# Second layer: the Vector engine's and Scalar engine's per-batch order of work rearranged (leaky sums, h2, next normalisation, code watch, sigmoids)

A Trainium2 kernel in raw Bass, reviewed for correctness before it was run.

## The reference

~~~python
import numpy as np
import jax
import jax.numpy as jnp
def _softmax(x, axis=-1):
    return jax.nn.softmax(x, axis=axis)
def _gelu(x):
    return jax.nn.gelu(x, approximate=True)
def _silu(x):
    return jax.nn.silu(x)
def _sigmoid(x):
    return jax.nn.sigmoid(x)
def _layernorm(x, axis=-1, eps=1e-05):
    m = jnp.mean(x, axis=axis, keepdims=True)
    v = jnp.var(x, axis=axis, keepdims=True)
    return (x - m) / jnp.sqrt(v + eps)
def _scatter_add(tgt, idx, src, axis=0):
    return tgt.at[idx].add(src)
def _segment_sum(src, seg, n):
    return jax.ops.segment_sum(src, seg, n)
kernel_name = 'mk_adj_preln_d2_adj_r2_98bc9c'
def setup_inputs(seed: int=0):
    np.random.seed(seed)
    _w = jnp.asarray
    def _rec_inputs():
        import jax
        import jax.numpy as jnp
        _gk = jax.random.key(seed)
        x = -0.0002928 + 1 * jax.random.normal(jax.random.fold_in(_gk, 1), (16, 512, 128), jnp.float32)
        _w = (1.0 + jnp.arange(512, dtype=jnp.float32)) ** (-0.5)
        _w = _w / _w.mean()
        _pij = jnp.clip(0.0078125 * _w[:, None] * _w[None, :], 0.0, 1.0)
        _a = jax.random.uniform(jax.random.fold_in(_gk, 2), (16, 512, 512)) < _pij
        adj = _a.astype(jnp.int32)
        return (x, adj)
    x, adj = _rec_inputs()
    def _L0_gnn_setup():
        import jax, jax.numpy as jnp
        import numpy as np
        ALPHA = 0.2
        NEG_BIG = -9000000000000000.0
        key = jax.random.key(seed)
        k1, k2, k3, k4 = jax.random.split(key, 4)
        bs, N, Fin, Fout = (4, 2048, 128, 128)
        inp = jax.random.normal(k1, (bs, N, Fin), dtype=jnp.float32)
        adj = jax.random.randint(k2, (bs, N, N), 0, 2, dtype=jnp.int32)
        W = jax.random.normal(k3, (Fin, Fout), dtype=jnp.float32) * (1.414 / np.sqrt(Fin))
        a = jax.random.normal(k4, (2 * Fout, 1), dtype=jnp.float32) * 0.1
        return {'input': inp, 'adj': adj, 'W': W, 'a': a}
    _L0_gnn_all = _L0_gnn_setup()
    _L0_gnn_in = {k: v for k, v in _L0_gnn_all.items() if k in ('W', 'a')}
    del _L0_gnn_all
    def _L1_gnn_setup():
        import jax, jax.numpy as jnp
        import numpy as np
        B, S, D = (64, 256, 128)
        def _leaky(x):
            return jnp.where(x >= 0, x, 0.2 * x)
        key = jax.random.key(seed)
        k = jax.random.split(key, 6)
        stdv = 1.0 / np.sqrt(D)
        return {'hidden': jax.random.normal(k[0], (B, S, D), dtype=jnp.float32), 'adj': jax.random.randint(k[1], (B, S, S), 0, 5, dtype=jnp.int32), 'a0': jax.random.uniform(k[2], (D, 1), jnp.float32, -stdv, stdv), 'a1': jax.random.uniform(k[3], (D, 1), jnp.float32, -stdv, stdv), 'a2': jax.random.uniform(k[4], (D, 1), jnp.float32, -stdv, stdv), 'a3': jax.random.uniform(k[5], (D, 1), jnp.float32, -stdv, stdv), 'bias': jnp.zeros((D,), dtype=jnp.float32)}
    _L1_gnn_all = _L1_gnn_setup()
    _L1_gnn_in = {k: v for k, v in _L1_gnn_all.items() if k in ('a0', 'a1', 'a2', 'a3', 'bias')}
    del _L1_gnn_all
    return {'x': x, 'adj': adj, 'L0_gnn_W': _L0_gnn_in['W'], 'L0_gnn_a': _L0_gnn_in['a'], 'L1_gnn_a0': _L1_gnn_in['a0'], 'L1_gnn_a1': _L1_gnn_in['a1'], 'L1_gnn_a2': _L1_gnn_in['a2'], 'L1_gnn_a3': _L1_gnn_in['a3'], 'L1_gnn_bias': _L1_gnn_in['bias']}
def reference(x, adj, L0_gnn_W, L0_gnn_a, L1_gnn_a0, L1_gnn_a1, L1_gnn_a2, L1_gnn_a3, L1_gnn_bias):
    import jax
    import jax.numpy as jnp
    def _L0_gnn_ref(input, adj, W, a):
        import jax, jax.numpy as jnp
        import numpy as np
        ALPHA = 0.2
        NEG_BIG = -9000000000000000.0
        h = jnp.matmul(input, W)
        Fout = W.shape[1]
        a1 = a[:Fout, 0]
        a2 = a[Fout:, 0]
        f1 = jnp.einsum('bnf,f->bn', h, a1)
        f2 = jnp.einsum('bnf,f->bn', h, a2)
        e = jax.nn.leaky_relu(f1[:, :, None] + f2[:, None, :], negative_slope=ALPHA)
        logits = jnp.where(adj > 0, e, NEG_BIG)
        attention = jax.nn.softmax(logits, axis=1)
        h_prime = jnp.matmul(attention, h)
        return jax.nn.elu(h_prime)
    def _L1_gnn_ref(hidden, adj, a0, a1, a2, a3, bias):
        import jax, jax.numpy as jnp
        import numpy as np
        B, S, D = (64, 256, 128)
        def _leaky(x):
            return jnp.where(x >= 0, x, 0.2 * x)
        h = hidden
        def e_of(a):
            return _leaky(jnp.einsum('bid,bjd->bij', h * a[:, 0], h))
        e0, e1, e2, e3 = (e_of(a0), e_of(a1), e_of(a2), e_of(a3))
        neg_inf = jnp.float32(-jnp.finfo(e0.dtype).max)
        alpha = jnp.where(adj == 1, e0, neg_inf)
        alpha = jnp.where(adj == 2, e1, alpha)
        alpha = jnp.where(adj == 3, e2, alpha)
        alpha = jnp.where(adj == 4, e3, alpha)
        alpha = jax.nn.sigmoid(alpha)
        return jnp.einsum('bij,bjd->bid', alpha, h) + bias
    h = jnp.maximum(_layernorm(x, axis=-1), 0.0)
    x = x + _L0_gnn_ref(h, adj, L0_gnn_W, L0_gnn_a)
    h = jnp.maximum(_layernorm(x, axis=-1), 0.0)
    x = x + _L1_gnn_ref(h, adj, L1_gnn_a0, L1_gnn_a1, L1_gnn_a2, L1_gnn_a3, L1_gnn_bias)
    return x
_drawn_inputs = setup_inputs
def setup_inputs(seed=0):
    import zlib
    import numpy as np
    out = dict(_drawn_inputs(seed))
    spreads = {'L1_gnn_bias': (0.0, 0.1)}
    factors = {}
    for name, (base, spread) in spreads.items():
        noise = np.random.default_rng([zlib.crc32(name.encode()), seed]).standard_normal(out[name].shape)
        drawn = base * np.exp(spread * noise) if base else spread * noise
        out[name] = jnp.asarray(drawn.astype(out[name].dtype))
    for name, factor in factors.items():
        out[name] = (out[name] * factor).astype(out[name].dtype)
    return out
~~~

## The kernel before

This version passed the check below.

~~~python
from contextlib import ExitStack
import concourse.bass as bass
from concourse import mybir
P = 128
ALU = mybir.AluOpType
ACT = mybir.ActivationFunctionType
F32 = mybir.dt.float32
BF16 = mybir.dt.bfloat16
I32 = mybir.dt.int32
F32R = mybir.dt.float32r
AX = mybir.AxisListType
SLOPE = 0.2
EPS = 1e-5
BIG = float(2 ** 55)
def at_least(value):
    return max(value, 0) if isinstance(value, int) else value
class Batch:
    def __init__(self, i, k):
        self.inside = i is not None
        self.n = k if i is None else 2 * i + k
        self.q = k % 2
        self.half = k // 2 if i is None else i + k // 2
def build(nc, x, adj, W, a, a0, a1, a2, a3, bias, out):
    B, N, D = x.shape
    C = N // P
    STAT = 6
    assert N == 4 * P and D == P and B % 2 == 0
    x_rows = x.rearrange("b (p c) d -> p b c d", c=C)
    adj_rows = adj.rearrange("b (p c) j -> p b c j", c=C)
    out_rows = out.rearrange("b (p c) d -> p b c d", c=C)
    with ExitStack() as ctx:
        def sb(name, shape, dt=F32):
            return ctx.enter_context(nc.sbuf_tensor(name, shape, dt))
        def sem(name):
            return ctx.enter_context(nc.semaphore(name))
        rows = sb("rows", [P, B, C, D])
        codes = sb("codes", [P, B, C, N], BF16)
        excess = sb("excess", [P, B])
        W_wide = sb("W_wide", [P, D + 1])
        WT = sb("WT", [P, P])
        a_cols = sb("a_cols", [P, 2])
        wa1_twice = sb("wa1_twice", [P, 64])
        ones = sb("ones", [P, 1])
        ones_r = sb("ones_r", [64, P], F32R)
        gate = sb("gate", [P, 4])
        bias_col = sb("bias_col", [P, 1])
        ident = sb("ident", [P, P])
        ident_bf = sb("ident_bf", [P, P], BF16)
        minus_one = sb("minus_one", [P, 1])
        minus_half = sb("minus_half", [P, C])
        odd = sb("odd", [P, 1])
        flag = sb("flag", [1, 1], I32)
        stats = sb("stats", [P, C, STAT])
        mean_var = sb("mean_var", [P, 2, C, 2])
        var_eps = sb("var_eps", [P, 2, C])
        rstd = sb("rstd", [P, 2, C])
        xn = sb("xn", [P, 2, C, D])
        pen = sb("pen", [P, 2, C, N], BF16)
        h2 = sb("h2", [P, 2, C, D])
        hT = sb("hT", [P, 2, N])
        ahT = sb("ahT", [P, 2, N])
        h_parts = sb("h_parts", [P, 2, 2, N], F32R)
        ah_parts = sb("ah_parts", [P, 2, 2, N], F32R)
        f1_parts = sb("f1_parts", [64, N], F32R)
        f2_x4 = sb("f2_x4", [P, C])
        top = sb("top", [P, C])
        neg_top = sb("neg_top", [P, C])
        total = sb("total", [P, C])
        inv_total = sb("inv_total", [P, C])
        logit = sb("logit", [P, 2, C, N])
        prob = sb("prob", [P, 2, C, N])
        hn = sb("hn", [P, C, D])
        oexp = sb("oexp", [P, N])
        orelu = sb("orelu", [P, N])
        u = sb("u", [P, N])
        y = sb("y", [P, N])
        res = sb("res", [P, 2, C, D])
        ps = ctx.enter_context(nc.psum_tensor("ps", [P, 8, 512], F32))
        S_BANK, H_BANK, T_BANK, F_BANK, O_BANK, H3_BANK, OT_BANK = 0, 2, 4, 5, 6, 7, 7
        psT, psF, psO, psOT = (ps[:, n, :] for n in (T_BANK, F_BANK, O_BANK, OT_BANK))
        psT_rows, psOT_rows = (t.rearrange("p (c d) -> p c d", c=C) for t in (psT, psOT))
        H_WIDE = D + 1
        assert (C - 1) * H_WIDE <= 512 and 2 * H_WIDE <= 512
        def h_most(b):
            return ps[:, H_BANK + b.q, 0:(C - 1) * H_WIDE].rearrange("p (c e) -> p c e", c=C - 1)
        def h_last(b):
            return ps[:, H3_BANK, b.q * H_WIDE:(b.q + 1) * H_WIDE]
        dve_tick, pool_tick, sp_tick, act_tick = (sem(n) for n in ("dve_tick", "pool_tick", "sp_tick", "act_tick"))
        params_in = sem("params_in")
        consts = sem("consts")
        wa1_clear = sem("wa1_clear")
        WT_ps = sem("WT_ps")
        WT_sb = sem("WT_sb")
        wa_ps = sem("wa_ps")
        wide_sb = sem("wide_sb")
        x_in = [sem(f"x_in{q}") for q in range(2)]
        adj_in = [sem(f"adj_in{q}") for q in range(2)]
        bn0, mv0, ve0, rstd0, xn0 = (sem(n) for n in ("bn0", "mv0", "ve0", "rstd0", "xn0"))
        xT0, hT0, f1_ps, f1_high, f1_sb, f2_sb, h_ps = (sem(n) for n in (
            "xT0", "hT0", "f1_ps", "f1_high", "f1_sb", "f2_sb", "h_ps"))
        pen0 = sem("pen0")
        s_ps, relu0, leaky0, top_sb = (sem(n) for n in ("s_ps", "relu0", "leaky0", "top_sb"))
        prob0, inv_sb, hn_sb = (sem(n) for n in ("prob0", "inv_sb", "hn_sb"))
        o_ps0, elu_parts, capped, u_sb, oT0, rows0 = (sem(n) for n in (
            "o_ps0", "elu_parts", "capped", "u_sb", "oT0", "rows0"))
        watched, odd_sb, flag_ps = sem("watched"), sem("odd_sb"), sem("flag_ps")
        bn1, mv1, ve1, rstd1, xn1, h2_sb, pen1 = (sem(n) for n in (
            "bn1", "mv1", "ve1", "rstd1", "xn1", "h2_sb", "pen1"))
        xT1, h_high, h_low, ahT1, ah_high, ah_low = (sem(n) for n in (
            "xT1", "h_high", "h_low", "ahT1", "ah_high", "ah_low"))
        e_ps, relu1, leaky1, prob1 = (sem(n) for n in ("e_ps", "relu1", "leaky1", "prob1"))
        o_ps1, y_sb, oT1, res_sb = (sem(n) for n in ("o_ps1", "y_sb", "oT1", "res_sb"))
        stored = [sem(f"stored{q}") for q in range(2)]
        flag_sb = sem("flag_sb")
        g_turn, g_adj, g_bn, g_mv, g_ve, g_rstd, g_xn, g_h2 = (sem(n) for n in (
            "g_turn", "g_adj", "g_bn", "g_mv", "g_ve", "g_rstd", "g_xn", "g_h2"))
        g_xT, g_hT, g_pen, g_ahT, g_e, g_relu, g_leaky, g_prob = (sem(n) for n in (
            "g_xT", "g_hT", "g_pen", "g_ahT", "g_e", "g_relu", "g_leaky", "g_prob"))
        g_o, g_y, g_oT, g_res, g_stored = (sem(n) for n in ("g_o", "g_y", "g_oT", "g_res", "g_stored"))
        g_codes, g_pens = codes[:, 0, :, :], [codes[:, 1 + k, :, :] for k in range(4)]
        block = ctx.enter_context(nc.Block())
        LEAD, TAIL = 2, 2
        FIRST, LAST = 4, B - LEAD
        def steps(eng, layer0, layer1, change):
            for t in range(-LEAD, FIRST):
                layer0(None, t)
            with eng.Fori(FIRST // 2, LAST // 2) as i:
                for s in range(2):
                    layer0(i, s)
            layer0(None, LAST)
            change()
            for t in range(1, FIRST):
                layer1(None, t)
            with eng.Fori(FIRST // 2, LAST // 2) as i:
                for s in range(2):
                    layer1(i, s)
            for t in range(LAST, B + TAIL):
                layer1(None, t)
        def is_start(b):
            return isinstance(b.n, int) and b.n < 2
        def ahead(i, t):
            return (0, Batch(i, t + LEAD)) if has(i, t + LEAD) else (1, Batch(None, t + LEAD - B))
        def ahead1(i, t):
            return has(i, t + LEAD) and not is_start(Batch(i, t + LEAD))
        def has(i, k):
            return i is not None or 0 <= k < B
        def back_rows(b):
            return psOT_rows if isinstance(b.n, int) and b.n >= B - 2 else psT_rows
        def batch_rows(n):
            return rows[:, n, :, :] if isinstance(n, int) else rows[:, bass.ds(n, 1), :, :].rearrange("p b c d -> p (b c) d")
        def batch_codes(n):
            return codes[:, n, :, :] if isinstance(n, int) else codes[:, bass.ds(n, 1), :, :].rearrange("p b c j -> p (b c) j")
        def dram_batch(t, n):
            return t[:, n, :, :] if isinstance(n, int) else t[:, bass.ds(n, 1), :, :].rearrange("p b c d -> p (b c) d")
        PARAMS = 8
        KINDS = 4
        @block.sync
        def _(sp):
            with nc.allow_non_contiguous_dma(reason="one number to a partition, once"):
                sp.dma_start(W_wide[:, 0:D], W).then_inc(params_in, 16)
                for k in range(2):
                    sp.dma_start(a_cols[:, k:k + 1], a[k * D:(k + 1) * D, :]).then_inc(params_in, 16)
                for k, g in enumerate((a0, a1, a2, a3)):
                    sp.dma_start(gate[:, k:k + 1], g).then_inc(params_in, 16)
                sp.dma_start(bias_col[:, :], bias.rearrange("(d o) -> d o", o=1)).then_inc(params_in, 16)
            def load_x(b):
                sp.dma_start(batch_rows(b.n), dram_batch(x_rows, b.n)).then_inc(x_in[b.q], 16)
            def store(b):
                sp.wait_ge(res_sb, b.n + 1)
                sp.sem_inc(sp_tick, 1)
                sp.dma_start(dram_batch(out_rows, b.n), res[:, b.q, :, :]).then_inc(stored[b.q], 16)
            for q in range(2):
                load_x(Batch(None, q))
            with sp.Fori(1, B // 2) as i:
                for q in range(2):
                    sp.wait_ge(x_in[q], 16 * i)
                    sp.sem_inc(sp_tick, 1)
                    load_x(Batch(i, q))
            for q in range(2):
                store(Batch(None, q))
            with sp.Fori(1, B // 2) as i:
                for q in range(2):
                    sp.wait_ge(stored[q], 16 * i)
                    sp.sem_inc(sp_tick, 1)
                    store(Batch(i, q))
            for q in range(2):
                sp.wait_ge(stored[q], 16 * (B // 2))
            sp.wait_ge(flag_sb, 1)
            with sp.If(sp.value_load(flag[0:1, 0:1], min_val=0, max_val=1) > 0):
                sp.sem_inc(g_turn, 1)
                with sp.Fori(0, B) as n:
                    sp.wait_ge(g_res, n + 1)
                    sp.sem_inc(sp_tick, 1)
                    sp.dma_start(dram_batch(out_rows, n), res[:, 0, :, :]).then_inc(g_stored, 16)
                    sp.wait_ge(g_stored, 16 * n + 16)
                    sp.sem_inc(g_turn, 1)
            sp.end_ifs()
        @block.gpsimd
        def _(pool):
            nc.gpsimd.memset(wa1_twice[:, :], 0.0).then_inc(wa1_clear, 1)
            nc.gpsimd.memset(ones[:, :], 1.0).then_inc(consts, 1)
            nc.gpsimd.memset(ones_r[:, :].bitcast(F32), 1.0).then_inc(consts, 1)
            nc.gpsimd.memset(minus_one[:, :], -1.0).then_inc(consts, 1)
            nc.gpsimd.memset(minus_half[:, :], -0.5).then_inc(consts, 1)
            nc.gpsimd.memset(ident[:, :], 0.0).then_inc(consts, 1)
            nc.gpsimd.memset(ident_bf[:, :], 0.0).then_inc(consts, 1)
            pool.wait_ge(consts, 6)
            for t in (ident, ident_bf):
                nc.gpsimd.affine_select(out=t[:, :], in_=t[:, :], compare_op=ALU.not_equal, fill=1.0, base=0,
                                        pattern=[[-1, P]], channel_multiplier=1).then_inc(consts, 1)
            def load_adj(b):
                pool.wait_ge(adj_in[b.q], 16 * b.half)
                pool.dma_start(batch_codes(b.n), dram_batch(adj_rows, b.n)).then_inc(adj_in[b.q], 16)
            def deviation(b, mv, ve, rs):
                pool.wait_ge(mv, b.n + 1)
                pool.sem_inc(pool_tick, 1)
                nc.gpsimd.tensor_scalar(var_eps[:, b.q, :], mean_var[:, b.q, :, 1], EPS, None,
                                        ALU.add).then_inc(ve, 1)
                pool.wait_ge(ve, b.n + 1)
                nc.gpsimd.tensor_tensor(rstd[:, b.q, :], var_eps[:, b.q, :], minus_half[:, :],
                                        ALU.pow).then_inc(rs, 1)
            def layer0(i, t):
                if has(i, t - 2):
                    b = Batch(i, t - 2)
                    pool.wait_ge(elu_parts, b.n + 1)
                    pool.wait_ge(oT0, b.n)
                    pool.sem_inc(pool_tick, 1)
                    nc.gpsimd.tensor_scalar(oexp[:, :], oexp[:, :], 1.0, None, ALU.min).then_inc(capped, 1)
                    pool.wait_ge(capped, b.n + 1)
                    nc.gpsimd.tensor_tensor(u[:, :], oexp[:, :], orelu[:, :], ALU.add).then_inc(u_sb, 1)
                if t < B:
                    layer, b = ahead(i, t)
                    if layer == 0:
                        load_adj(b)
                    deviation(b, (mv0, mv1)[layer], (ve0, ve1)[layer], (rstd0, rstd1)[layer])
            def layer1(i, t):
                if ahead1(i, t):
                    deviation(Batch(i, t + 2), mv1, ve1, rstd1)
                if has(i, t + 1):
                    b = Batch(i, t + 1)
                    pool.wait_ge(ahT1, b.n + 1)
                    pool.wait_ge(e_ps, at_least(2 * (b.n - 1)))
                    pool.sem_inc(pool_tick, 1)
                    nc.gpsimd.tensor_copy(ah_parts[:, b.q, 0, :], ahT[:, b.q, :]).then_inc(ah_high, 1)
                    pool.wait_ge(ah_high, b.n + 1)
                    nc.gpsimd.tensor_tensor(ah_parts[:, b.q, 1, :], ahT[:, b.q, :], ah_parts[:, b.q, 0, :].bitcast(F32),
                                            ALU.subtract).then_inc(ah_low, 1)
            def change():
                layer0(None, B - 1)
                layer0(None, B)
                layer1(None, -1)
                layer1(None, 0)
                layer0(None, B + 1)
            steps(pool, layer0, layer1, change)
            pool.wait_ge(flag_sb, 1)
            with pool.If(pool.value_load(flag[0:1, 0:1], min_val=0, max_val=1) > 0):
                with pool.Fori(0, B) as n:
                    pool.wait_ge(g_turn, n + 1)
                    pool.sem_inc(pool_tick, 1)
                    pool.dma_start(g_codes, dram_batch(adj_rows, n)).then_inc(g_adj, 16)
                    pool.wait_ge(g_mv, n + 1)
                    pool.sem_inc(pool_tick, 1)
                    nc.gpsimd.tensor_scalar(var_eps[:, 0, :], mean_var[:, 0, :, 1], EPS, None, ALU.add).then_inc(g_ve, 1)
                    pool.wait_ge(g_ve, n + 1)
                    nc.gpsimd.tensor_tensor(rstd[:, 0, :], var_eps[:, 0, :], minus_half[:, :], ALU.pow).then_inc(g_rstd, 1)
            pool.end_ifs()
        @block.vector
        def _(dve):
            def moments(layer, b):
                if layer == 0:
                    dve.wait_ge(x_in[b.q], 16 * (b.half + 1))
                else:
                    dve.wait_ge(rows0, b.n + 1)
                dve.wait_ge((mv0, mv1)[layer], b.n)
                if layer == 1 and is_start(b):
                    dve.wait_ge(mv0, B)
                dve.sem_inc(dve_tick, 1)
                for c in range(C):
                    last = nc.vector.bn_stats(stats[:, c, :], batch_rows(b.n)[:, c, :])
                last.then_inc((bn0, bn1)[layer], 1)
            def merge(layer, b):
                dve.wait_ge((xn0, xn1)[layer], at_least(b.n - 1))
                if layer == 1 and is_start(b):
                    dve.wait_ge(xn0, B)
                dve.wait_ge((bn0, bn1)[layer], b.n + 1)
                dve.sem_inc(dve_tick, 1)
                for c in range(C):
                    last = nc.vector.bn_aggr(mean_var[:, b.q, c, :], stats[:, c, :])
                last.then_inc((mv0, mv1)[layer], 1)
            def normalise(layer, b):
                dve.wait_ge((xT0, xT1)[layer], at_least(b.n - 1))
                if layer == 1:
                    dve.wait_ge(h2_sb, at_least(b.n - 1))
                    if is_start(b):
                        dve.wait_ge(xT0, B)
                dve.wait_ge((rstd0, rstd1)[layer], b.n + 1)
                for c in range(C):
                    last = nc.vector.tensor_scalar(xn[:, b.q, c, :], batch_rows(b.n)[:, c, :], mean_var[:, b.q, c, 0:1],
                                                   rstd[:, b.q, c:c + 1], ALU.subtract, ALU.mult)
                last.then_inc((xn0, xn1)[layer], 1)
            def penalty(b, compare, value, done):
                nc.vector.tensor_scalar(pen[:, b.q, :, :], batch_codes(b.n), value, -BIG, compare,
                                        ALU.mult).then_inc(done, 1)
            dve.wait_ge(WT_ps, 1)
            nc.vector.tensor_copy(WT[:, :], psT[:, 0:P]).then_inc(WT_sb, 1)
            dve.wait_ge(wa_ps, 1)
            for column in (0, 32):
                nc.vector.tensor_copy(wa1_twice[:, column:column + 1], psF[:, 0:1]).then_inc(wide_sb, 1)
            nc.vector.tensor_copy(W_wide[:, D:D + 1], psF[:, 1:2]).then_inc(wide_sb, 1)
            def scale_h(i, t):
                if has(i, t - 1):
                    b = Batch(i, t - 1)
                    dve.wait_ge(prob0, C * (b.n + 1))
                    nc.vector.reciprocal(inv_total[:, :], total[:, :]).then_inc(inv_sb, 1)
                    dve.wait_ge(inv_sb, b.n + 1)
                    dve.wait_ge(h_ps, b.n + 1)
                    dve.wait_ge(o_ps0, b.n)
                    nc.vector.tensor_tensor(hn[:, 0:C - 1, :], h_most(b)[:, :, 0:D],
                                            inv_total[:, 0:C - 1].unsqueeze(2).to_broadcast([P, C - 1, D]), ALU.mult)
                    nc.vector.tensor_scalar(hn[:, C - 1, :], h_last(b)[:, 0:D], inv_total[:, C - 1:C], None,
                                            ALU.mult).then_inc(hn_sb, 1)
            def finish0(i, t):
                if has(i, t - 2):
                    b = Batch(i, t - 2)
                    dve.wait_ge(oT0, b.n + 1)
                    nc.vector.scalar_tensor_tensor(batch_rows(b.n), back_rows(b), -1.0, batch_rows(b.n),
                                                   ALU.add, ALU.add).then_inc(rows0, 1)
            def layer0(i, t):
                scale_h(i, t)
                for c in range(C):
                    if has(i, t):
                        b = Batch(i, t)
                        if c == 0:
                            dve.wait_ge(prob0, C * b.n)
                        dve.wait_ge(relu0, C * b.n + c + 1)
                        dve.sem_inc(dve_tick, 1)
                        nc.vector.tensor_tensor_reduce(logit[:, b.q, c, :], ps[:, S_BANK + c % 2, :],
                                                       logit[:, b.q, c, :], -SLOPE, 3.0e38, ALU.add, ALU.min,
                                                       neg_top[:, c:c + 1]).then_inc(leaky0, 1)
                    if c == 1:
                        moments(*ahead(i, t))
                    if c == 2:
                        merge(*ahead(i, t))
                if has(i, t + 1):
                    b = Batch(i, t + 1)
                    dve.wait_ge(adj_in[b.q], 16 * (b.half + 1))
                    dve.wait_ge(s_ps, at_least(C * (b.n - 1)))
                    penalty(b, ALU.is_le, 0.0, pen0)
                    dve.wait_ge(f1_high, b.n + 1)
                    nc.vector.tensor_tensor(f1_parts[32:64, :], psF[32:64, :], f1_parts[32:64, :].bitcast(F32),
                                            ALU.subtract).then_inc(f1_sb, 1)
                normalise(*ahead(i, t))
                if has(i, t + 1):
                    b = Batch(i, t + 1)
                    dve.wait_ge(h_ps, b.n + 1)
                    dve.wait_ge(relu0, C * b.n)
                    nc.vector.tensor_scalar(f2_x4[:, 0:C - 1], h_most(b)[:, :, D], 4.0, None, ALU.mult)
                    nc.vector.tensor_scalar(f2_x4[:, C - 1:C], h_last(b)[:, D:D + 1], 4.0, None,
                                            ALU.mult).then_inc(f2_sb, 1)
                finish0(i, t)
            def layer1(i, t):
                if ahead1(i, t):
                    moments(1, Batch(i, t + 2))
                    merge(1, Batch(i, t + 2))
                if has(i, t + 1):
                    b = Batch(i, t + 1)
                    dve.wait_ge(h_high, b.n + 1)
                    dve.wait_ge(ah_low, at_least(b.n - 1))
                    nc.vector.tensor_scalar(ahT[:, b.q, :], psT, 0.0, gate[:, 0:1], ALU.max, ALU.mult).then_inc(ahT1, 1)
                    dve.wait_ge(e_ps, at_least(2 * (b.n - 1)))
                    nc.vector.scalar_tensor_tensor(h_parts[:, b.q, 1, :], psT, 0.0,
                                                   h_parts[:, b.q, 0, :].bitcast(F32), ALU.max,
                                                   ALU.subtract).then_inc(h_low, 1)
                for pair in range(2):
                    if has(i, t):
                        b = Batch(i, t)
                        two = slice(2 * pair, 2 * pair + 2)
                        dve.wait_ge(relu1, 2 * b.n + pair + 1)
                        nc.vector.tensor_tensor(logit[:, b.q, two, :], ps[:, S_BANK + 2 * pair:S_BANK + 2 * pair + 2, :],
                                                logit[:, b.q, two, :], ALU.add).then_inc(leaky1, 1)
                    if pair == 0 and has(i, t + 1):
                        b = Batch(i, t + 1)
                        if is_start(b):
                            dve.wait_ge(s_ps, C * B)
                        dve.wait_ge(adj_in[b.q], 16 * (b.half + 1))
                        penalty(b, ALU.not_equal, 1.0, pen1)
                    if pair == 0 and has(i, t):
                        b = Batch(i, t)
                        dve.wait_ge(xn1, b.n + 1)
                        dve.wait_ge(o_ps1, at_least(b.n - 1))
                        nc.vector.tensor_scalar(h2[:, b.q, :, :], xn[:, b.q, :, :], 0.0, None, ALU.max).then_inc(h2_sb, 1)
                if ahead1(i, t):
                    normalise(1, Batch(i, t + 2))
                if has(i, t - 2):
                    b = Batch(i, t - 2)
                    dve.wait_ge(oT1, b.n + 1)
                    dve.wait_ge(stored[b.q], 16 * b.half)
                    nc.vector.tensor_tensor(res[:, b.q, :, :], psOT_rows, batch_rows(b.n), ALU.add).then_inc(res_sb, 1)
            def change():
                layer0(None, B - 1)
                scale_h(None, B)
                layer1(None, -1)
                finish0(None, B)
                layer1(None, 0)
                finish0(None, B + 1)
            steps(dve, layer0, layer1, change)
            dve.wait_ge(watched, B)
            nc.vector.tensor_reduce(odd[:, :], excess[:, :], AX.X, ALU.max).then_inc(odd_sb, 1)
            dve.wait_ge(flag_ps, 1)
            nc.vector.tensor_scalar(flag[:, :], psF[0:1, 0:1], 0.0, None, ALU.is_gt).then_inc(flag_sb, 1)
            dve.wait_ge(flag_sb, 1)
            with dve.If(dve.value_load(flag[0:1, 0:1], min_val=0, max_val=1) > 0):
                with dve.Fori(0, B) as n:
                    dve.wait_ge(g_turn, n + 1)
                    for c in range(C):
                        last = nc.vector.bn_stats(stats[:, c, :], batch_rows(n)[:, c, :])
                    last.then_inc(g_bn, 1)
                    dve.wait_ge(g_bn, n + 1)
                    dve.sem_inc(dve_tick, 1)
                    for c in range(C):
                        last = nc.vector.bn_aggr(mean_var[:, 0, c, :], stats[:, c, :])
                    last.then_inc(g_mv, 1)
                    dve.wait_ge(g_rstd, n + 1)
                    for c in range(C):
                        last = nc.vector.tensor_scalar(xn[:, 0, c, :], batch_rows(n)[:, c, :], mean_var[:, 0, c, 0:1],
                                                       rstd[:, 0, c:c + 1], ALU.subtract, ALU.mult)
                    last.then_inc(g_xn, 1)
                    dve.wait_ge(g_xn, n + 1)
                    nc.vector.tensor_scalar(h2[:, 0, :, :], xn[:, 0, :, :], 0.0, None, ALU.max).then_inc(g_h2, 1)
                    dve.wait_ge(g_adj, 16 * n + 16)
                    for k in range(KINDS):
                        last = nc.vector.tensor_scalar(g_pens[k], g_codes, float(k + 1), -BIG, ALU.not_equal, ALU.mult)
                    last.then_inc(g_pen, 1)
                    dve.wait_ge(g_hT, n + 1)
                    for k in range(KINDS):
                        nc.vector.tensor_scalar(ahT[:, 0, :], psT, 0.0, gate[:, k:k + 1], ALU.max,
                                                ALU.mult).then_inc(g_ahT, 1)
                        dve.wait_ge(g_relu, KINDS * n + k + 1)
                        nc.vector.tensor_tensor(logit[:, 0, :, :], ps[:, S_BANK:S_BANK + C, :], logit[:, 0, :, :],
                                                ALU.add).then_inc(g_leaky, 1)
                    dve.wait_ge(g_oT, n + 1)
                    nc.vector.tensor_tensor(res[:, 0, :, :], psOT_rows, batch_rows(n), ALU.add).then_inc(g_res, 1)
            dve.end_ifs()
        @block.scalar
        def _(act):
            def exponentials(b, c):
                act.wait_ge(leaky0, C * b.n + c + 1)
                if c == 0:
                    act.wait_ge(hn_sb, b.n)
                    act.wait_ge(o_ps0, at_least(b.n - 1))
                nc.scalar.activation(prob[:, b.q, c, :], logit[:, b.q, c, :], ACT.Exp, bias=neg_top[:, c:c + 1],
                                     scale=-1.0, accum_out=total[:, c:c + 1]).then_inc(prob0, 1)
            def layer0(i, t):
                for c in range(C):
                    if has(i, t):
                        b = Batch(i, t)
                        if c == 0:
                            act.wait_ge(f2_sb, b.n + 1)
                            act.wait_ge(prob0, at_least(C * (b.n - 1)))
                        act.wait_ge(s_ps, C * b.n + c + 1)
                        nc.scalar.activation(logit[:, b.q, c, :], ps[:, S_BANK + c % 2, :], ACT.Relu,
                                             bias=f2_x4[:, c:c + 1], scale=4.0).then_inc(relu0, 1)
                    if c == 1 and has(i, t + 1):
                        b = Batch(i, t + 1)
                        act.wait_ge(xT0, b.n + 1)
                        act.wait_ge(h_ps, b.n)
                        nc.scalar.activation(hT[:, 0, :], psT, ACT.Relu).then_inc(hT0, 1)
                    if c == 1 and has(i, t):
                        exponentials(Batch(i, t), 0)
                if has(i, t + 1):
                    b = Batch(i, t + 1)
                    act.wait_ge(f1_ps, b.n + 1)
                    act.wait_ge(s_ps, C * b.n)
                    nc.scalar.activation(f1_parts[:, :], psF[0:64, :], ACT.Copy).then_inc(f1_high, 1)
                if has(i, t):
                    for c in range(1, C):
                        exponentials(Batch(i, t), c)
                if has(i, t - 1):
                    b = Batch(i, t - 1)
                    act.wait_ge(o_ps0, b.n + 1)
                    act.wait_ge(u_sb, b.n)
                    nc.scalar.activation(oexp[:, :], psO, ACT.Exp)
                    nc.scalar.activation(orelu[:, :], psO, ACT.Relu).then_inc(elu_parts, 1)
            def layer1(i, t):
                if has(i, t + 1):
                    b = Batch(i, t + 1)
                    act.wait_ge(xT1, b.n + 1)
                    act.wait_ge(e_ps, at_least(2 * (b.n - 1)))
                    nc.scalar.activation(h_parts[:, b.q, 0, :], psT, ACT.Relu).then_inc(h_high, 1)
                for pair in range(2):
                    if has(i, t):
                        b = Batch(i, t)
                        two = slice(2 * pair, 2 * pair + 2)
                        if is_start(b):
                            act.wait_ge(prob0, C * B)
                            act.wait_ge(o_ps0, B)
                        act.wait_ge(prob1, at_least(2 * (b.n - 2) + pair + 1))
                        act.wait_ge(e_ps, 2 * b.n + pair + 1)
                        nc.scalar.activation(logit[:, b.q, two, :], ps[:, S_BANK + 2 * pair:S_BANK + 2 * pair + 2, :],
                                             ACT.Relu, scale=4.0).then_inc(relu1, 1)
                    if has(i, t):
                        b = Batch(i, t)
                        if pair == 1:
                            act.wait_ge(pen1, b.n + 1)
                            act.sem_inc(act_tick, 1)
                            nc.scalar.activation(batch_codes(b.n), batch_codes(b.n), ACT.Relu, bias=minus_one[:, 0:1],
                                                 accum_out=excess[:, b.n:b.n + 1] if isinstance(b.n, int) else
                                                 excess[:, bass.ds(b.n, 1)]).then_inc(watched, 1)
                        act.wait_ge(leaky1, 2 * b.n + pair + 1)
                        act.wait_ge(o_ps1, at_least(b.n - 1))
                        nc.scalar.activation(prob[:, b.q, two, :], logit[:, b.q, two, :], ACT.Sigmoid,
                                             scale=SLOPE).then_inc(prob1, 1)
                if has(i, t - 1):
                    b = Batch(i, t - 1)
                    act.wait_ge(o_ps1, b.n + 1)
                    act.wait_ge(oT1, b.n)
                    nc.scalar.activation(y[:, :], psO, ACT.Identity, bias=bias_col[:, 0:1]).then_inc(y_sb, 1)
            act.wait_ge(params_in, 16 * PARAMS)
            act.wait_ge(consts, 8)
            def change():
                layer0(None, B - 1)
                layer1(None, -1)
                layer0(None, B)
                layer1(None, 0)
            steps(act, layer0, layer1, change)
            act.wait_ge(flag_sb, 1)
            with act.If(act.value_load(flag[0:1, 0:1], min_val=0, max_val=1) > 0):
                with act.Fori(0, B) as n:
                    act.wait_ge(g_xT, n + 1)
                    nc.scalar.activation(hT[:, 0, :], psT, ACT.Relu).then_inc(g_hT, 1)
                    for k in range(KINDS):
                        act.wait_ge(g_e, KINDS * n + k + 1)
                        nc.scalar.activation(logit[:, 0, :, :], ps[:, S_BANK:S_BANK + C, :], ACT.Relu,
                                             scale=4.0).then_inc(g_relu, 1)
                        act.wait_ge(g_leaky, KINDS * n + k + 1)
                        nc.scalar.activation(prob[:, k % 2, :, :], logit[:, 0, :, :], ACT.Sigmoid,
                                             scale=SLOPE).then_inc(g_prob, 1)
                    act.wait_ge(g_o, n + 1)
                    nc.scalar.activation(y[:, :], psO, ACT.Identity, bias=bias_col[:, 0:1]).then_inc(g_y, 1)
            act.end_ifs()
        @block.tensor
        def _(pe):
            pe.wait_ge(params_in, 16 * PARAMS)
            pe.wait_ge(consts, 8)
            nc.tensor.transpose(psT[:, 0:P], W_wide[:, 0:D], ident[:, :]).then_inc(WT_ps, 1)
            pe.wait_ge(WT_sb, 1)
            nc.tensor.matmul(psF[:, 0:2], WT[:, :], a_cols[:, :], start=True, stop=True).then_inc(wa_ps, 1)
            pe.wait_ge(wide_sb, 3)
            def xn_flat(q):
                return xn[:, q, :, :].rearrange("p c d -> p (c d)")
            def transpose_rows(dst, src, done):
                for c in range(C):
                    last = nc.tensor.transpose(dst[:, c * P:(c + 1) * P], src[:, c * P:(c + 1) * P], ident[:, :])
                last.then_inc(done, 1)
            def penalise(bank, penalty, cj):
                for ci in range(C):
                    last = nc.tensor.matmul(ps[:, bank, ci * P:(ci + 1) * P],
                                            penalty[:, ci, cj:N:C], ident_bf[:, :],
                                            start=False, stop=ci == C - 1, skip_group_check=True)
                return last
            def arguments(b, c):
                bank = S_BANK + c % 2
                if c == 0:
                    pe.wait_ge(f1_sb, b.n + 1)
                    pe.wait_ge(pen0, b.n + 1)
                pe.wait_ge(leaky0, at_least(C * b.n + c - 1))
                nc.tensor.matmul(ps[:, bank, :], ones_r[:, :], f1_parts[:, :], start=True, stop=False,
                                 skip_group_check=True)
                penalise(bank, pen[:, b.q, :, :], c).then_inc(s_ps, 1)
            def weigh(b, c):
                if c == 0:
                    pe.wait_ge(hn_sb, b.n + 1)
                    pe.wait_ge(elu_parts, b.n)
                last = nc.tensor.matmul(psO, hn[:, c, :], prob[:, b.q, c, :], start=(c == 0), stop=(c == C - 1),
                                        skip_group_check=True)
                if c == C - 1:
                    last.then_inc(o_ps0, 1)
            def layer0(i, t):
                now, ahead, behind, last_one = has(i, t), has(i, t + 1), has(i, t - 1), has(i, t - 2)
                if now:
                    arguments(Batch(i, t), 0)
                    arguments(Batch(i, t), 1)
                if ahead:
                    b = Batch(i, t + 1)
                    pe.wait_ge(xn0, b.n + 1)
                    pe.wait_ge(rows0, at_least(b.n - 3))
                    transpose_rows(psT, xn_flat(b.q), xT0)
                if behind:
                    weigh(Batch(i, t - 1), 0)
                if now:
                    arguments(Batch(i, t), 2)
                    arguments(Batch(i, t), 3)
                if ahead:
                    b = Batch(i, t + 1)
                    pe.wait_ge(hT0, b.n + 1)
                    pe.wait_ge(f1_sb, b.n)
                    nc.tensor.matmul(psF[0:64, :], wa1_twice[:, :], hT[:, 0, :], start=True, stop=True).then_inc(f1_ps, 1)
                if behind:
                    for c in range(1, C):
                        weigh(Batch(i, t - 1), c)
                if last_one:
                    b = Batch(i, t - 2)
                    if back_rows(b) is psOT_rows:
                        pe.wait_ge(hn_sb, B)
                    pe.wait_ge(u_sb, b.n + 1)
                    pe.wait_ge(rows0, b.n)
                    transpose_rows(back_rows(b).rearrange("p c d -> p (c d)"), u, oT0)
                if ahead:
                    b = Batch(i, t + 1)
                    pe.wait_ge(hn_sb, at_least(b.n - 1))
                    for c in range(C):
                        last = nc.tensor.matmul(h_most(b)[:, c, :] if c < C - 1 else h_last(b),
                                                hT[:, 0, c * P:(c + 1) * P], W_wide[:, :], start=True, stop=True)
                    last.then_inc(h_ps, 1)
            def products(b, pair):
                if pair == 0:
                    if is_start(b):
                        pe.wait_ge(leaky0, C * B)
                        pe.wait_ge(hn_sb, B)
                    pe.wait_ge(h_low, b.n + 1)
                    pe.wait_ge(ah_low, b.n + 1)
                    pe.wait_ge(pen1, b.n + 1)
                pe.wait_ge(leaky1, at_least(2 * b.n + pair - 1))
                for c in (2 * pair, 2 * pair + 1):
                    for left, right in ((0, 0), (0, 1), (1, 0)):
                        nc.tensor.matmul(ps[:, S_BANK + c, :], ah_parts[:, b.q, left, c * P:(c + 1) * P],
                                         h_parts[:, b.q, right, :], start=(left == right == 0), stop=False,
                                         skip_group_check=True)
                    last = penalise(S_BANK + c, pen[:, b.q, :, :], c)
                last.then_inc(e_ps, 1)
            def layer1(i, t):
                if has(i, t + 1):
                    b = Batch(i, t + 1)
                    if is_start(b):
                        pe.wait_ge(rows0, B - 2)
                    pe.wait_ge(xn1, b.n + 1)
                    pe.wait_ge(h_low, b.n)
                    transpose_rows(psT, xn_flat(b.q), xT1)
                if has(i, t):
                    products(Batch(i, t), 0)
                    products(Batch(i, t), 1)
                if has(i, t - 2):
                    b = Batch(i, t - 2)
                    if is_start(b):
                        pe.wait_ge(rows0, B)
                    pe.wait_ge(y_sb, b.n + 1)
                    pe.wait_ge(res_sb, b.n)
                    transpose_rows(psOT, y, oT1)
                if has(i, t - 1):
                    b = Batch(i, t - 1)
                    if is_start(b):
                        pe.wait_ge(elu_parts, B)
                    pe.wait_ge(h2_sb, b.n + 1)
                    pe.wait_ge(prob1, 2 * (b.n + 1))
                    pe.wait_ge(y_sb, b.n)
                    for c in range(C):
                        last = nc.tensor.matmul(psO, h2[:, b.q, c, :], prob[:, b.q, c, :], start=(c == 0),
                                                stop=(c == C - 1))
                    last.then_inc(o_ps1, 1)
            def change():
                layer0(None, B - 1)
                layer1(None, -1)
                layer0(None, B)
                layer1(None, 0)
                layer0(None, B + 1)
            steps(pe, layer0, layer1, change)
            pe.wait_ge(odd_sb, 1)
            nc.tensor.matmul(psF[0:1, 0:1], odd[:, :], ones[:, :], start=True, stop=True).then_inc(flag_ps, 1)
            pe.wait_ge(flag_sb, 1)
            with pe.If(pe.value_load(flag[0:1, 0:1], min_val=0, max_val=1) > 0):
                with pe.Fori(0, B) as n:
                    pe.wait_ge(g_xn, n + 1)
                    transpose_rows(psT, xn_flat(0), g_xT)
                    pe.wait_ge(g_pen, n + 1)
                    pe.wait_ge(g_h2, n + 1)
                    for k in range(KINDS):
                        pe.wait_ge(g_ahT, KINDS * n + k + 1)
                        for c in range(C):
                            nc.tensor.matmul(ps[:, S_BANK + c, :], ahT[:, 0, c * P:(c + 1) * P], hT[:, 0, :],
                                             start=True, stop=False, skip_group_check=True)
                            last = penalise(S_BANK + c, g_pens[k], c)
                        last.then_inc(g_e, 1)
                        pe.wait_ge(g_prob, KINDS * n + k + 1)
                        for c in range(C):
                            last = nc.tensor.matmul(psO, h2[:, 0, c, :], prob[:, k % 2, c, :], start=(k == c == 0),
                                                    stop=(k == KINDS - 1 and c == C - 1), skip_group_check=True)
                    last.then_inc(g_o, 1)
                    pe.wait_ge(g_y, n + 1)
                    transpose_rows(psOT, y, g_oT)
            pe.end_ifs()
_INS = ['x', 'adj', 'L0_gnn_W', 'L0_gnn_a', 'L1_gnn_a0', 'L1_gnn_a1', 'L1_gnn_a2', 'L1_gnn_a3', 'L1_gnn_bias']
_OUTS = [((16, 512, 128), 'float32')]
def kernel(**inputs):
    import numpy as _np
    import concourse.bacc as _bacc
    from concourse import mybir as _mybir
    from concourse.bass_utils import run_bass_kernel_spmd as _run
    nc = _bacc.Bacc("TRN2", target_bir_lowering=False, num_devices=1)
    arrays, args = {}, []
    for name in _INS:
        a = _np.ascontiguousarray(inputs[name])
        arrays[f"in_{name}_dram"] = a
        args.append(nc.dram_tensor(f"in_{name}_dram", a.shape, _mybir.dt.from_np(a.dtype), kind="ExternalInput").ap())
    for i, (shape, dtype) in enumerate(_OUTS):
        dt = _mybir.dt.from_np(_np.dtype(dtype))
        args.append(nc.dram_tensor(f"out_{i}_dram", shape, dt, kind="ExternalOutput").ap())
    build(nc, *args)
    r = _run(nc, [arrays], core_ids=[0])
    got = tuple(r.results[0][f"out_{i}_dram"] for i in range(len(_OUTS)))
    return got[0]
~~~

## The change

The change reorders the second layer's per-batch work so that the Scalar and Vector engines wait less on each other. On the Scalar engine the check of the adjacency codes moves to the front, both Relu evacuations run next, and both sigmoids follow. On the Vector engine the leaky sum becomes a helper, `leaky_sum`. The normalisation of the batch two ahead and the next penalty fill the gap between the two leaky sums, and the rectified copy `h2` is made after the second one, since only the output matmul needs it.

~~~diff
--- before.py
+++ after.py
@@ -357,8 +357,13 @@
                     nc.vector.tensor_scalar(f2_x4[:, 0:C - 1], h_most(b)[:, :, D], 4.0, None, ALU.mult)
                     nc.vector.tensor_scalar(f2_x4[:, C - 1:C], h_last(b)[:, D:D + 1], 4.0, None,
                                             ALU.mult).then_inc(f2_sb, 1)
                 finish0(i, t)
+            def leaky_sum(b, pair):
+                two = slice(2 * pair, 2 * pair + 2)
+                dve.wait_ge(relu1, 2 * b.n + pair + 1)
+                nc.vector.tensor_tensor(logit[:, b.q, two, :], ps[:, S_BANK + 2 * pair:S_BANK + 2 * pair + 2, :],
+                                        logit[:, b.q, two, :], ALU.add).then_inc(leaky1, 1)
             def layer1(i, t):
                 if ahead1(i, t):
                     moments(1, Batch(i, t + 2))
                     merge(1, Batch(i, t + 2))
@@ -370,28 +375,24 @@
                     dve.wait_ge(e_ps, at_least(2 * (b.n - 1)))
                     nc.vector.scalar_tensor_tensor(h_parts[:, b.q, 1, :], psT, 0.0,
                                                    h_parts[:, b.q, 0, :].bitcast(F32), ALU.max,
                                                    ALU.subtract).then_inc(h_low, 1)
-                for pair in range(2):
-                    if has(i, t):
-                        b = Batch(i, t)
-                        two = slice(2 * pair, 2 * pair + 2)
-                        dve.wait_ge(relu1, 2 * b.n + pair + 1)
-                        nc.vector.tensor_tensor(logit[:, b.q, two, :], ps[:, S_BANK + 2 * pair:S_BANK + 2 * pair + 2, :],
-                                                logit[:, b.q, two, :], ALU.add).then_inc(leaky1, 1)
-                    if pair == 0 and has(i, t + 1):
-                        b = Batch(i, t + 1)
-                        if is_start(b):
-                            dve.wait_ge(s_ps, C * B)
-                        dve.wait_ge(adj_in[b.q], 16 * (b.half + 1))
-                        penalty(b, ALU.not_equal, 1.0, pen1)
-                    if pair == 0 and has(i, t):
-                        b = Batch(i, t)
-                        dve.wait_ge(xn1, b.n + 1)
-                        dve.wait_ge(o_ps1, at_least(b.n - 1))
-                        nc.vector.tensor_scalar(h2[:, b.q, :, :], xn[:, b.q, :, :], 0.0, None, ALU.max).then_inc(h2_sb, 1)
+                if has(i, t):
+                    leaky_sum(Batch(i, t), 0)
+                if has(i, t + 1):
+                    b = Batch(i, t + 1)
+                    if is_start(b):
+                        dve.wait_ge(s_ps, C * B)
+                    dve.wait_ge(adj_in[b.q], 16 * (b.half + 1))
+                    penalty(b, ALU.not_equal, 1.0, pen1)
                 if ahead1(i, t):
                     normalise(1, Batch(i, t + 2))
+                if has(i, t):
+                    b = Batch(i, t)
+                    leaky_sum(b, 1)
+                    dve.wait_ge(xn1, b.n + 1)
+                    dve.wait_ge(o_ps1, at_least(b.n - 1))
+                    nc.vector.tensor_scalar(h2[:, b.q, :, :], xn[:, b.q, :, :], 0.0, None, ALU.max).then_inc(h2_sb, 1)
                 if has(i, t - 2):
                     b = Batch(i, t - 2)
                     dve.wait_ge(oT1, b.n + 1)
                     dve.wait_ge(stored[b.q], 16 * b.half)
@@ -486,30 +487,29 @@
                     b = Batch(i, t + 1)
                     act.wait_ge(xT1, b.n + 1)
                     act.wait_ge(e_ps, at_least(2 * (b.n - 1)))
                     nc.scalar.activation(h_parts[:, b.q, 0, :], psT, ACT.Relu).then_inc(h_high, 1)
-                for pair in range(2):
-                    if has(i, t):
-                        b = Batch(i, t)
-                        two = slice(2 * pair, 2 * pair + 2)
-                        if is_start(b):
-                            act.wait_ge(prob0, C * B)
-                            act.wait_ge(o_ps0, B)
+                if has(i, t):
+                    b = Batch(i, t)
+                    act.wait_ge(pen1, b.n + 1)
+                    act.sem_inc(act_tick, 1)
+                    nc.scalar.activation(batch_codes(b.n), batch_codes(b.n), ACT.Relu, bias=minus_one[:, 0:1],
+                                         accum_out=excess[:, b.n:b.n + 1] if isinstance(b.n, int) else
+                                         excess[:, bass.ds(b.n, 1)]).then_inc(watched, 1)
+                    if is_start(b):
+                        act.wait_ge(prob0, C * B)
+                        act.wait_ge(o_ps0, B)
+                    for pair in range(2):
                         act.wait_ge(prob1, at_least(2 * (b.n - 2) + pair + 1))
                         act.wait_ge(e_ps, 2 * b.n + pair + 1)
-                        nc.scalar.activation(logit[:, b.q, two, :], ps[:, S_BANK + 2 * pair:S_BANK + 2 * pair + 2, :],
-                                             ACT.Relu, scale=4.0).then_inc(relu1, 1)
-                    if has(i, t):
-                        b = Batch(i, t)
-                        if pair == 1:
-                            act.wait_ge(pen1, b.n + 1)
-                            act.sem_inc(act_tick, 1)
-                            nc.scalar.activation(batch_codes(b.n), batch_codes(b.n), ACT.Relu, bias=minus_one[:, 0:1],
-                                                 accum_out=excess[:, b.n:b.n + 1] if isinstance(b.n, int) else
-                                                 excess[:, bass.ds(b.n, 1)]).then_inc(watched, 1)
+                        nc.scalar.activation(logit[:, b.q, 2 * pair:2 * pair + 2, :],
+                                             ps[:, S_BANK + 2 * pair:S_BANK + 2 * pair + 2, :], ACT.Relu,
+                                             scale=4.0).then_inc(relu1, 1)
+                    for pair in range(2):
                         act.wait_ge(leaky1, 2 * b.n + pair + 1)
                         act.wait_ge(o_ps1, at_least(b.n - 1))
-                        nc.scalar.activation(prob[:, b.q, two, :], logit[:, b.q, two, :], ACT.Sigmoid,
+                        nc.scalar.activation(prob[:, b.q, 2 * pair:2 * pair + 2, :],
+                                             logit[:, b.q, 2 * pair:2 * pair + 2, :], ACT.Sigmoid,
                                              scale=SLOPE).then_inc(prob1, 1)
                 if has(i, t - 1):
                     b = Batch(i, t - 1)
                     act.wait_ge(o_ps1, b.n + 1)
~~~

## The check

The check is the build for the chip, then a run in the instruction-level simulator with its race detector on. The run must end, and the outputs must be finite and agree with the reference within bounds. The ways it can end:

A. it passes
B. a data race: two accesses to the same memory (SBUF, PSUM or DRAM) that nothing orders, a PSUM bank conflict among them
C. a semaphore race: a wait that different increments can meet, or an increment or clear that is not ordered with a wait and can change what the wait sees
D. deadlock or hang: instructions wait on each other for ever, whether the build finds the cycle, the simulator stops, or the run times out
E. NaN or inf turns up in an output or on the way
F. wrong values: finite, but they differ from the reference by more than the check allows
G. a read of memory that was never written or still holds another tile's data, or an access out of bounds
H. the build refuses the kernel: no space, an operand or instruction that the hardware rules do not allow, or a check of the builder such as low-precision accumulation
I. the chip stops the program with an error

## The review, before the run

**Vector order in `layer1(i, t)`.** The old order was: leaky pair 0 of t, penalty of t+1, h2 of t, leaky pair 1 of t, `normalise(1, t+2)`. The new order is: leaky pair 0, penalty, `normalise(1, t+2)`, leaky pair 1, h2 of t. So h2 of t and the normalisation of t+2 have changed places.

They share a buffer. `xn` has two slots chosen by `b.q`, and batches t and t+2 use the same one. h2 reads `xn[:, b.q, :, :]`, and `normalise` overwrites that slot for t+2. The unchanged guard in `normalise` is `dve.wait_ge(h2_sb, at_least(b.n - 1))`. With b.n = t+2 it asks for h2_sb >= t+1, which means that h2 of batch t is finished. The only increment of `h2_sb` is the `.then_inc(h2_sb, 1)` on h2, on the same engine.

**With numbers.**
- In `change()`, `layer1(None, -1)` has no batch t, and `ahead1` is false because batch 1 is a start batch. Nothing there waits on h2.
- In `layer1(None, 0)`, `ahead1` is true because batch 2 is not a start batch.
- `moments` and `merge` for batch 2 need rows0 >= 3 and xn1 >= 1, which are met.
- ahT and h_low for batch 1 need h_high >= 2, which the Scalar engine supplies.
- `leaky_sum` pair 0 needs relu1 >= 1, which arrives. The penalty for batch 1 passes.
- `normalise(1, Batch 2)` passes xT1 >= 1 and then waits for h2_sb >= 1. The value is 0.
- The instruction that would make it 1 is h2 of batch 0, later in the same stream. The Trainium skill's PSUM page says that the Vector queue is strict FIFO, so nothing later can overtake the wait.

**What then stops.** xn1 stays at 2, so the tensor engine's transpose of batch 2 (`pe.wait_ge(xn1, b.n + 1)`, 3) never starts. leaky1 stays at 1, so the second sigmoid of batch 0 (leaky1 >= 2) never starts. No batch of layer 1 is stored, because res_sb stays at 0. The start batches 0 and 1 are normalised from layer 0 with `at_least` giving 0, so the first layer completes and the stop comes right after it.

Lowering the wait would not help. `normalise` would then replace `xn` of batch t before h2 read it.

**Scalar order.** The watch of batch t now comes first. It needs pen1 >= t+1, which the Vector engine posts in step t-1, before any wait on step t's Relu. That forms no cycle. It rewrites `batch_codes` in place only after that penalty has read it, so it is ordered.

**Relu and sigmoid grouping.** Both Relus need e_ps, and neither waits for a sigmoid of the same batch. `products` pair 1 needs leaky1 >= 2n, the previous batch's second sum, so two Relus ahead of the sigmoids are safe. Both logit pairs are guarded by prob1 of batch n-2.

**PSUM banks 0 to 3.** Pair 0 is rewritten after leaky1 >= 2n-1 and pair 1 after leaky1 >= 2n. The helper keeps one increment per pair, so the counts hold.

**h2 slots.** h2 still waits o_ps1 >= n-1 before reusing its slot. Its later position is harmless for `h2` itself; the trouble is its source `xn`.

**Shapes, dtypes and numerics.** Operands and formulas are unchanged. No new read of unwritten memory appears, and the build has nothing new to refuse on operand rules.

**Least trusted place.** The `normalise(1, Batch(i, t + 2))` call placed ahead of the h2 instruction whose semaphore it waits on.

Chances: A 2%, B 1%, C 1%, D 94%, E 0.5%, F 1%, G 0%, H 0.5%, I 0%.

Forecast: D

## The result

The version deadlocked.

~~~text
DeadlockException: Deadlock detected!
simulate(): machine quiescent with 5 timeline(s) still parked — deadlock:
  core 0 I-102: parked on SemWait { wait: SyncWait { sync_type: semaphore, id: 164, ant_name: Some("res_sb"), wait_mode: sem_ge_imm, wait_value: Some(1), wait_reg: None }, receive_overhead_ns: 0 }
  core 0 I-1105: parked on SemWait { wait: SyncWait { sync_type: semaphore, id: 149, ant_name: Some("h2_sb"), wait_mode: sem_ge_imm, wait_value: Some(1), wait_reg: None }, receive_overhead_ns: 11 }
  core 0 I-1863: parked on SemWait { wait: SyncWait { sync_type: semaphore, id: 159, ant_name: Some("leaky1"), wait_mode: sem_ge_imm, wait_value: Some(2), wait_reg: None }, receive_overhead_ns: 4 }
  core 0 I-2641: parked on SemWait { wait: SyncWait { sync_type: semaphore, id: 148, ant_name: Some("xn1"), wait_mode: sem_ge_imm, wait_value: Some(3), wait_reg: None }, receive_overhead_ns: 12 }
  core 0 I-370: parked on SemWait { wait: SyncWait { sync_type: semaphore, id: 145, ant_name: Some("mv1"), wait_mode: sem_ge_imm, wait_value: Some(4), wait_reg: None }, receive_overhead_ns: 8 }
  Core 0: DVE waits for an instruction of its own.
  The program has branches, so an instruction said to be still to come may never run.
  Core 0: DVE is stuck at I-1105 (EventSemaphore, just before kernel.py:298): h2_sb (Sem149) is 0 and must be >= 1. DVE I-1114 (TensorScalarPtr, kernel.py:394) would add 1, but comes 7 instructions after this wait, on the same engine; 7 more instructions would add to it.
  Core 0: PE is stuck at I-2641 (EventSemaphore, just before kernel.py:553): xn1 (Sem148) is 2 and must be >= 3. DVE I-1109 (TensorScalarPtr, kernel.py:298) would add 1, but comes 4 instructions after I-1105, where DVE is stuck; 5 more instructions would add to it.
  Core 0: SP is stuck at I-102 (EventSemaphore, just before kernel.py:171): res_sb (Sem164) is 0 and must be >= 1. DVE I-1189 (TensorTensor, kernel.py:399) would add 1, but comes 56 instructions after I-1105, where DVE is stuck; 7 more instructions would add to it.
  Core 0: ACT is stuck at I-1863 (EventSemaphore, just before kernel.py:510): leaky1 (Sem159) is 1 and must be >= 2. DVE I-1111 (TensorTensor, kernel.py:364) would add 1, but comes 5 instructions after I-1105, where DVE is stuck; 14 more instructions would add to it.
  Core 0: PL is stuck at I-370 (EventSemaphore, just before kernel.py:217): mv1 (Sem145) is 3 and must be >= 4. DVE I-1130 (BNStatsAggregate, kernel.py:288) would add 1, but comes 18 instructions after I-1105, where DVE is stuck; 4 more instructions would add to it.
~~~

## The repair

A later version passed the same check. Against the failing version:

~~~diff
--- before.py
+++ after.py
@@ -384,14 +384,15 @@
                         dve.wait_ge(s_ps, C * B)
                     dve.wait_ge(adj_in[b.q], 16 * (b.half + 1))
                     penalty(b, ALU.not_equal, 1.0, pen1)
+                if has(i, t):
+                    b = Batch(i, t)
+                    dve.wait_ge(xn1, b.n + 1)
+                    dve.wait_ge(o_ps1, at_least(b.n - 1))
+                    nc.vector.tensor_scalar(h2[:, b.q, :, :], xn[:, b.q, :, :], 0.0, None, ALU.max).then_inc(h2_sb, 1)
                 if ahead1(i, t):
                     normalise(1, Batch(i, t + 2))
                 if has(i, t):
-                    b = Batch(i, t)
-                    leaky_sum(b, 1)
-                    dve.wait_ge(xn1, b.n + 1)
-                    dve.wait_ge(o_ps1, at_least(b.n - 1))
-                    nc.vector.tensor_scalar(h2[:, b.q, :, :], xn[:, b.q, :, :], 0.0, None, ALU.max).then_inc(h2_sb, 1)
+                    leaky_sum(Batch(i, t), 1)
                 if has(i, t - 2):
                     b = Batch(i, t - 2)
                     dve.wait_ge(oT1, b.n + 1)
~~~

## Which parts matter

Each of these was run through the same check:

- only the part of the repair at lines 387 to 387 (from `if ahead1(i, t):`) of the failing version: failed with a data race ("RaceCondition: Single-core race (core 0) / READ(xn) without proper synchronization with prior op WRITE(xn) which is DVE instruction #492, but this READ is only synchronized with DVE instructions through #491. / Prior Instruction I-1109 : DVE TensorScalarPtr wait:S[rstd1]>=3 out=[dt.float32@xn_set:[[1024, 128], [1, 128]]] in=[dt.float32@rows_set+1024:[[8192, 128], [1, 128]], dt.float32@mean_var_set:[[16, 128], [1, 1]], dt.float32@rstd_set:[[8, 128], [1, 1]]] op0=AluOpType.subtract reverse0=False op1=AluOpType.mult reverse1=False apply_transpose=False is_t")
- only the part of the repair at lines 390 to 394 (from `b = Batch(i, t)`) of the failing version: deadlocked, as before

## Why

**Cause.** In the Vector engine's `layer1(i, t)` the change moved `normalise(1, Batch(i, t + 2))` ahead of the h2 instruction of batch t. `normalise` still holds `dve.wait_ge(h2_sb, at_least(b.n - 1))` before its first write. With b.n = t + 2 that asks for h2_sb >= t + 1, which is true only after h2 of batch t. The only line that raises `h2_sb` is that h2, `...ALU.max).then_inc(h2_sb, 1)`. In code order the waiter now stands first and the holder after it, on one in-order engine. The engine waits for itself.

**Events.** The first step of layer 1 where both calls exist is `layer1(None, 0)` inside `change()`. In `layer1(None, -1)`, `ahead1` is false because batch 1 is a start batch. The start batches are normalised from `layer0`, where `at_least(b.n - 1)` is 0. In `layer1(None, 0)` b.n is 2, so the wait is h2_sb >= 1 while the value is 0. The tool says exactly this: `h2_sb (Sem149) is 0 and must be >= 1`, just before the `tensor_scalar` of `normalise`. The instruction that would add 1 `comes 7 instructions after this wait, on the same engine`.

**The other four engines.** They wait on DVE instructions behind that point.
- PE needs xn1 >= 3 to transpose batch 2. The increment is 4 instructions after the stuck wait.
- ACT needs leaky1 >= 2 for the second sigmoid of batch 0. That leaky sum is 5 instructions after.
- Pool needs mv1 >= 4, which the `merge` of batch 3 raises, 18 instructions after.
- SP needs res_sb >= 1 for its first store, 56 instructions after.

None of these four is a cause.

**The repair.** Two edits do the work together. The h2 block is inserted after the penalty and before `if ahead1(i, t):`. The late h2 block after `leaky_sum(b, 1)` is removed. The wait in `normalise` is untouched and is now met by an earlier instruction. Replacing `leaky_sum(b, 1)` by `leaky_sum(Batch(i, t), 1)` only respells the call. The Scalar engine's new order and the helper are kept in the repaired version, which passed, so they are not at fault.

**What the part runs decide.**
- The removal alone deadlocked. It leaves no instruction that raises `h2_sb`, so this agrees with the cause.
- The insertion alone got past the stop and failed with a race. The prior write is to `xn`, reading `rows_set+1024`. One batch is C * D = 512 elements, so that is batch 2, and `S[rstd1]>=3` agrees. The printed text does not name the reader. By the code it fits the late h2 of batch 0, which reads the slot that batch 2 is overwriting under the long-satisfied `dve.wait_ge(xn1, b.n + 1)`. PE's transpose of batch 2 waits for xn1 >= 3, so it does not fit.

The wait therefore guards a real reuse of one `xn` slot. Putting h2 back in front is a cure and silences nothing. Lowering the wait would only trade the deadlock for overwritten data (not run).

**Not settled.** Nothing shown says whether the new order saves time, or at which wait the removal-only run stopped.

## On a chip

Yes, the kernel would hang on a chip: the wait precedes, in one engine's in-order stream, every instruction that raises `h2_sb`. This rests on the code and on the Trainium skill's page "Debugging Trainium Hangs", which lists an unsatisfiable set of semaphore waits among the usual causes of a kernel hang; no chip run is shown.

## The review in hindsight

The forecast and the cause were right. The step that decided it was to set the moved `normalise` against its unchanged guard, put b.n = t + 2 into `at_least(b.n - 1)`, and look for the only increment of `h2_sb`, which now stood later on the same engine. The first trip, the bound (1 against 0) and the stalled values of xn1, leaky1 and res_sb all match the report. Its remark that lowering the wait would not help agrees with the insertion-only run, where a read of `xn` raced the normalisation of batch 2.

One sentence is wrong: "the first layer completes and the stop comes right after it". In the Vector engine's `change()`, `finish0(None, B + 1)` stands after `layer1(None, 0)`, so the last residual add of layer 0, for batch 15, never runs. Reading `change()` to its end would have shown it. The error does not touch the verdict. Pool's stop on mv1 was not traced either.

## What to carry to other kernels

When instructions of one engine are reordered, list every wait inside a moved call, helpers included, and check that no increment it needs now stands later in the same stream. A wait on the engine's own semaphore that guards a buffer slot fixes the order of the reader before the next writer, so the reader has to stay ahead of the writer. Put the numbers of the first trip where both exist into the wait. Repair the order and leave the guard alone: here a read left behind the overwriting normalisation raced.
